# A change to a kernel

A Trainium2 kernel in raw Bass. Each change is traced through the code before it is run; then its result is given, and at the end why.

## The inputs

From the reference program:

~~~python
kernel_name = 'mk_flamingo_gated_d2_seqx_r8_b38d5e'
~~~

The reference program's inputs, by name, type and shape:

~~~text
x: float32 [1, 1024, 128]
ctx_1024: float32 [1, 6404, 128]
mask_BxS2_ik0: int32 [1, 6404]
g_xattn: float32 [2]
g_ffn: float32 [2]
L0_xattn_Wq: float32 [128, 128]
L0_xattn_bq: float32 [128]
L0_xattn_Wk: float32 [128, 128]
L0_xattn_bk: float32 [128]
L0_xattn_Wv: float32 [128, 128]
L0_xattn_bv: float32 [128]
L0_ffn_wf: float32 [128, 128]
L0_ffn_uf: float32 [128, 128]
L0_ffn_bf: float32 [128]
L0_ffn_wi: float32 [128, 128]
L0_ffn_ui: float32 [128, 128]
L0_ffn_bi: float32 [128]
L0_ffn_wc: float32 [128, 128]
L0_ffn_uc: float32 [128, 128]
L0_ffn_bc: float32 [128]
L0_ffn_wo: float32 [128, 128]
L0_ffn_uo: float32 [128, 128]
L0_ffn_bo: float32 [128]
L0_ffn_in_c: float32 [128]
L1_xattn_ln_t_g: float32 [128]
L1_xattn_ln_t_b: float32 [128]
L1_xattn_ln_a_g: float32 [128]
L1_xattn_ln_a_b: float32 [128]
L1_xattn_Wq: float32 [128, 128]
L1_xattn_bq: float32 [128]
L1_xattn_Wk: float32 [128, 128]
L1_xattn_bk: float32 [128]
L1_xattn_Wv: float32 [128, 128]
L1_xattn_bv: float32 [128]
L1_xattn_ln_p_g: float32 [128]
L1_xattn_ln_p_b: float32 [128]
L1_ffn_gate_weight: float32 [32, 128]
L1_ffn_gate_bias: float32 [32]
L1_ffn_w_gate: float32 [32, 128, 64]
L1_ffn_w_up: float32 [32, 128, 64]
L1_ffn_w_down: float32 [32, 64, 128]
L1_ffn_shared_w_gate: float32 [128, 64]
L1_ffn_shared_w_up: float32 [128, 64]
L1_ffn_shared_w_down: float32 [64, 128]
L1_ffn_anchor_w_gate: float32 [16, 128, 32]
L1_ffn_anchor_w_up: float32 [16, 128, 32]
L1_ffn_anchor_w_down: float32 [16, 32, 128]
~~~

## The kernel

This version passes the check below. Parts that the changes do not touch are left out, as marked.

~~~python
import concourse.bass as bass
from concourse import mybir
from concourse.alu_op_type import AluOpType as ALU
from contextlib import ExitStack
F32 = mybir.dt.float32
F16 = mybir.dt.float16
BF16 = mybir.dt.bfloat16
I32 = mybir.dt.int32
ACT = mybir.ActivationFunctionType
AX = mybir.AxisListType
D = 128
NQ = 1024
HALVES = 2
QT = 4
QH = QT * D
NK = 6404
FULL = NK // D
REST = NK - FULL * D
NT = FULL + 1
GRP = 4
NG = 12
TAIL0 = NG * GRP
TAILW = NK - TAIL0 * D
NE, ME = 32, 64
# ... lines 25 to 30 left out
SPLIT = 256.0
# ... lines 32 to 37 left out
LN_EPS = 1e-5
VW = 2 * D
C_F, C_L = 0, D
def build(nc, a):
    ctx = ExitStack()
    with ctx:
        def sb(name, shape, dt=F32):
            return ctx.enter_context(nc.sbuf_tensor(name, shape, dt))
# ... lines 46 to 48 left out
        def sem(name):
            if name not in made:
                made[name] = ctx.enter_context(nc.semaphore(name))
            return made[name]
        ctx_nat = sb("ctx_nat", [128, NT, D])
# ... lines 54 to 61 left out
        ident = sb("ident", [128, 128])
        ident16 = sb("ident16", [128, 128], F16)
# ... lines 64 to 69 stand in the diff
        wT = sb("wT", [128, len(WNAMES), 128])
        W = {n: wT[:, i, :] for i, n in enumerate(WNAMES)}
        wk0 = sb("wk0", [128, 128])
        wq1 = sb("wq1", [128, 128])
        wv1 = sb("wv1", [128, 128])
        gw = p_f[0:NE, 2, 0:D]
        gwT = sb("gwT", [128, NE])
        COLS = ["L0_xattn_bq", "L0_xattn_bk", "L0_ffn_bf", "L0_ffn_bi", "L0_ffn_bc", "L0_ffn_in_c",
# ... lines 78 to 80 left out
        C = {n: cols[:, i:i + 1] for i, n in enumerate(COLS)}
        ROWS = ["L0_xattn_bv", "L0_ffn_bo", "L1_xattn_bv", "L1_xattn_ln_p_g",
                "L1_xattn_ln_p_b"]
        rows = sb("rows", [128, len(ROWS), 128])
        R = {n: rows[:, i, :] for i, n in enumerate(ROWS)}
        gates = sb("gates", [128, 4])
        tg = sb("tg", [128, 4])
# ... lines 88 to 91 left out
        xres = sb("xres", [128, HALVES, QT, D])
        nrm = sb("nrm", [128, QT, D])
        avg = sb("avg", [128, QT, D])
        us = avg[:, 0:3, :]
        den = sb("den", [128, 2, QH])
        scr = sb("scr", [128, QT, D])
        opT = sb("opT", [128, QH])
        gt = sb("gt", [128, 3, QH])
        wraw = p_f[:, 0:2, :].rearrange("p a b -> p (a b)").rearrange("p (n d) -> p n d", d=D)
        rt = gt[:, :, :].rearrange("p a b -> p (a b)")[:, 0:8 * QT * NE].rearrange("p (i t e) -> p i t e", i=8, t=QT)
        junk = h_val[:, :, 0:D]
        qT = gt[:, 0, :]
        opT2 = gt[:, 2, :]
# ... lines 105 to 108 left out
        q_hi = sb("q_hi", [128, HALVES, QH], F16)
        q_lo = sb("q_lo", [128, HALVES, QH], F16)
        aug = sb("aug", [128, HALVES, QH], BF16)
        mx = sb("mx", [128, QT, NG + 1])
        small = sb("small", [128, 64])
        NLN = 12
        lnst = sb("lnst", [128, QT, 6])
        lnmv = sb("lnmv", [128, NLN + 1, QT, 2])
        lnve = sb("lnve", [128, NLN, QT])
        lnrs = sb("lnrs", [128, NLN, QT])
        mhalf = sb("mhalf", [128, NT])
        ck = sb("ck", [128, 8, NT])
# ... lines 121 to 137 left out
        cq = sb("cq", [128, HALVES, QT])
        sco = ps("sco", [128, GRP, 512])
        acc = ps("acc", [128, 2, 512])
        bk = [ps("bk6", [128, 512]), ps("bk7", [128, 512])]
        b6, b7 = bk
        block = ctx.enter_context(nc.Block())
# ... lines 144 to 150 stand in the diff
        def written(ph, side):
            lo, hi = LOOP[ph]
            return range(0, lo) if side == 0 else range(hi, NG)
# ... lines 154 to 168 left out
        CHUNKS = [(0, 12), (12, 24), (24, 36), (36, 50)]
        GROUPS = [(0, 3), (3, 6), (6, 9), (9, 13)]
        @block.sync
        def _(sp):
            cm = a["ctx_1024"].rearrange("a k d -> (a k) d")
            cmain = cm[0:FULL * D, :].rearrange("(p t) d -> p t d", t=FULL)
            for c, (lo, hi) in enumerate(CHUNKS):
                sp.dma_start(ctx_nat[:, lo:hi, :], cmain[:, lo:hi, :]).then_inc(sem(f"in_c{c}"), 16)
            sp.wait_ge(sem("clr"), 1)
            sp.dma_start(ctx_nat[0:REST, FULL, :], cm[FULL * D:NK, :]).then_inc(sem("in_rest"), 16)
# ... lines 179 to 184 stand in the diff
            sp.dma_start(gates[:, 2:4], a["g_ffn"].rearrange("(o d) -> o d", o=1).broadcast_to([128, 2])).then_inc(sem("in_v"), 16)
            sp.dma_start(seg[:, :], a["c_seg"]).then_inc(sem("in_k"), 16)
            sp.dma_start(lt4[:, :], a["c_lt4"]).then_inc(sem("in_k"), 16)
            sp.dma_start(cent[:, :], a["c_cent"]).then_inc(sem("in_u"), 16)
            sp.dma_start(wq1[:, :], a["L1_xattn_Wq"]).then_inc(sem("in_u"), 16)
            sp.dma_start(wv1[:, :], a["L1_xattn_Wv"]).then_inc(sem("in_u"), 16)
# ... lines 191 to 208 left out
            sp.wait_ge(sem("mx"), MX1)
            sp.dma_start(sel, a["c_sel"].rearrange("p (t d) -> p t d", t=MOE_T)).then_inc(sem("in_k"), 16)
            for h in H:
                sp.wait_ge(sem("y_out"), h + 1)
                sp.dma_start(a["out"].rearrange("a (h p t) d -> (a h) p t d", p=128, t=QT)[h], xres[:, h]).then_inc(sem("stored"), 16)
            sp.wait_ge(sem("stored"), 32)
        @block.gpsimd
        def _(pool):
            nc.gpsimd.memset(ctx_nat[:, FULL, :], 0.0)
# ... lines 218 to 223 stand in the diff
            pool.wait_ge(sem("coef0"), 1)
            nc.gpsimd.memset(coef[:, :, 48:49], 1.0).then_inc(sem("coef1"), 1)
            pool.wait_ge(sem("half"), 1)
# ... lines 227 to 246 stand in the diff
                        pool.wait_ge(sem("ht_m"), g - 1)
                    nc.gpsimd.tensor_tensor(pre_t[:, 2, s, 0:n, :], x, bc(6, t0, n), ALU.add).then_inc(sem("prep_m"), 1)
            def add(ph, t, s, n=D, first=False):
                c = NT * ph + t
                pool.wait_ge(sem("exps"), c + 1)
                b = ph % 2
                if first:
                    if ph >= 2:
                        pool.wait_ge(sem("den_ps"), ph - 1)
                    nc.gpsimd.tensor_copy(den[0:n, b, :], p_f[0:n, s, :]).then_inc(sem("added"), 1)
                else:
                    pool.wait_ge(sem("added"), c)
                    nc.gpsimd.tensor_tensor(den[0:n, b, :], den[0:n, b, :], p_f[0:n, s, :], ALU.add).then_inc(sem("added"), 1)
            def main(ph):
                pr = ph == 0
                def trip(g, slot, static):
# ... lines 263 to 269 stand in the diff
                        if static and ph in (1, 2) and i in (5, 13, 15):
                            inv_root(2 + 3 * (ph - 1) + (5, 13, 15).index(i))
                        elif static and ph == 3 and i in (5, 9):
                            inv_root(8 + (5, 9).index(i))
                        if static and ph == 1 and i == 1:
                            pool.wait_ge(sem("prep_split"), NG + 1)
                            pool.wait_ge(sem("prep_m"), NG + 1)
                            nc.gpsimd.memset(ctx_nat[:, 20, ME:D], 0.0)
                            nc.gpsimd.memset(ctx_nat[:, 41, ME:D], 0.0).then_inc(sem("stage_clr"), 1)
                        if static and ph == 2 and i == 4:
                            pool.wait_ge(sem("pv_done"), 2 * NT)
                            pool.wait_ge(sem("added"), 2 * NT + i + 1)
                            nc.gpsimd.memset(stage[2][ME:D, 20, :], 0.0).then_inc(sem("down_clr"), 1)
# ... lines 283 to 293 stand in the diff
                        trip(g, g % 2, True)
                else:
                    for g in written(ph, 0):
                        trip(g, None, True)
                    with pool.Fori(*LOOP[ph]) as g:
# ... lines 299 to 307 left out
            def low(h, t, s):
                pool.wait_ge(sem("hid_hi"), MOE_T * h + t + 1)
                nc.gpsimd.tensor_tensor(p_lo[:, s, :], p_f[:, 2 + s, :], p_hi[:, s, :], ALU.subtract).then_inc(sem("hid_lo"), 1)
# ... lines 311 to 319 left out
            low(1, MOE_T - 1, 0)
        @block.scalar
        def _(act):
            xv = a["x"].rearrange("a (h p t) d -> (a h) p t d", p=128, t=QT)
# ... lines 324 to 340 stand in the diff
                if c == 3:
# ... lines 342 to 358 stand in the diff
                if part == 0:
                    act.wait_ge(sem("t0"), h + 1)
                    nc.scalar.copy(opT[:, :], b6[:, :]).then_inc(sem("t0_sb"), 1)
                    act.wait_ge(sem("q0"), h + 1)
                    nc.scalar.activation(qT[:, :], b7[:, :], ACT.Identity, bias=C["L0_xattn_bq"]).then_inc(sem("q0_sb"), 1)
                else:
# ... lines 365 to 392 stand in the diff
                    nc.scalar.copy(aug[:, ph, :], b6[:, :]).then_inc(sem("aug_hi"), 1)
                else:
# ... lines 395 to 401 stand in the diff
                    gate(h, 0)
                    gate(h, 1)
                elif i == 8:
                    gate(h, 2)
                elif i == 11:
                    act.wait_ge(sem("f_sum"), h + 1)
                    nc.scalar.activation(avg[:, :, :], scr[:, :, :], ACT.Tanh).then_inc(sem("f_tanh"), 1)
# ... lines 409 to 411 left out
                elif i == 21:
                    act.wait_ge(sem("qc_sb"), h + 1)
                    nc.scalar.activation(qm[:, h, :], qg[:, h, :], ACT.Copy, scale=SPLIT, bias=SPLIT).then_inc(sem("qm"), 1)
            def gate(h, i):
                act.wait_ge(sem("gate_ps"), 3 * h + i + 1)
                act.wait_ge(sem("gate_bias"), 1)
# ... lines 418 to 424 stand in the diff
                elif i == 13:
                    act.wait_ge(sem("lg"), h + 1)
                    nc.scalar.activation(rt[:, 0, :, :].rearrange("p a b -> p (a b)"), b6[:, 0:QT * NE], ACT.Tanh, scale=0.5).then_inc(sem("lg_t"), 1)
                elif i == 19:
                    act.wait_ge(sem("cwT"), h + 1)
                    nc.scalar.mul(cw16[0:64, h, :], b6[0:64, :], CW_SCALE).then_inc(sem("cw_hi"), 1)
# ... lines 431 to 434 left out
                    act.wait_ge(sem("pv_done"), c - 3)
                elif ph and t < 3:
                    act.wait_ge(sem("pv_done"), c - 2)
# ... lines 438 to 445 left out
                act.wait_ge(sem("prep_pool"), g + 1)
# ... lines 447 to 458 left out
            def main(ph):
                pr = ph == 0
                def trip(g, slot, static):
                    if ph >= 2:
                        take_away(ph, g)
                    for s in range(GRP):
                        i = g * GRP + s
                        exps(ph, i, s, first=static and g == 0 and (s < 3 or ph == 0))
                        if ph == 3 and (static and 21 <= i < 24 or not static and s < CW):
                            w = i - 21 if static else s
                            t0 = 0 if static else (g - LOOP[3][0] + 1) * CW
# ... lines 470 to 508 left out
            def moe(h):
                def silu(t, s, first=False):
# ... lines 511 to 518 left out
                    nc.scalar.activation(den[:, s, :], sco[:, s, :], ACT.Silu, scale=1.0 / PROD).then_inc(sem("silu"), 1)
                def high(t, s, first=False):
                    c = MOE_T * h + t
                    act.wait_ge(sem("t2"), c + 1)
                    if not first:
                        act.wait_ge(sem("down"), c - 1)
# ... lines 525 to 536 stand in the diff
                    silu(2, 0)
                    high(1, 1, True)
                    with act.Fori(2, MOE_T - 2, 2) as t:
# ... lines 540 to 552 left out
        def _(dve):
            chain = [0]
            V = nc.vector
            def link(ins):
# ... lines 557 to 563 stand in the diff
                for q in range(QT):
# ... lines 565 to 570 stand in the diff
                                           ALU.subtract, ALU.mult)
                if done:
                    last.then_inc(sem(done), 1)
                else:
                    link(last)
            def over(v, n=QT):
                return v.unsqueeze(1).broadcast_to([128, n, v.shape[1]])
            def low(c):
                lo, hi = CHUNKS[c]
                dve.wait_ge(sem("c_hi"), c + 1)
                V.scalar_tensor_tensor(c_val[:, lo:hi, C_L:C_L + D], ctx_nat[:, lo:hi, :], SPLIT,
                                       c_val[:, lo:hi, C_F:C_F + D], ALU.mult, ALU.subtract).then_inc(sem("c_lo"), 1)
                if c == 3:
                    V.scalar_tensor_tensor(c_val[:, FULL, C_L:C_L + D], ctx_nat[:, FULL, :], SPLIT,
                                           c_val[:, FULL, C_F:C_F + D], ALU.mult, ALU.subtract).then_inc(sem("c_lo"), 1)
            def mean(c):
                lo, hi = CHUNKS[c]
                hi = NT if c == 3 else hi
                dve.wait_ge(sem("sum_ps"), c + 1)
                V.tensor_scalar(ck[:, 0, lo:hi], b6[:, lo:hi], -1.0 / (D * SPLIT), None, ALU.mult).then_inc(sem("mean"), 1)
            def query0(h):
                dve.wait_ge(sem("c0"), h + 1)
# ... lines 593 to 638 stand in the diff
                    dve.wait_ge(sem("tg"), 1)
                    link(V.tensor_tensor(scr[:, 0:3, :], us[:, :, :], over(avg[:, 3, :], 3), ALU.mult))
                elif part == 1:
                    link(V.reduce_sum(bcols[:, 0:3], scr[:, 0:3, :], axis=AX.X))
                elif part == 2:
                    link(V.tensor_tensor(bcols[:, 0:3], bcols[:, 0:3], cols[:, 2:5], ALU.add))
                    V.tensor_scalar(bcols[:, 3:4], C["L0_ffn_in_c"], 0.5, None, ALU.mult)
                    V.tensor_scalar(bcols[:, 0:2], bcols[:, 0:2], 0.5, None, ALU.mult).then_inc(sem("gate_bias"), 1)
                else:
                    h = part - 3
                    V.scalar_tensor_tensor(xres[:, h], over(R["L0_xattn_bv"]), tg[:, 0:1], xres[:, h], ALU.mult, ALU.add).then_inc(sem("consts"), 1)
# ... lines 650 to 655 left out
                V.reduce_max(mx[:, j, bass.ds(g, 1)], bank[:, 0:n], axis=AX.X).then_inc(sem("mx"), 1)
# ... lines 657 to 666 left out
            def main(ph):
                pr = ph == 0
                def trip(g, slot, static):
                    for s in range(GRP):
# ... lines 671 to 693 left out
                        if ph == 3 and (static and 21 <= i < 24 or not static and s < CW):
                            w = i - 21 if static else s
                            t0 = 0 if static else (g - LOOP[3][0] + 1) * CW
# ... lines 697 to 721 left out
            def shift(ph, part):
# ... lines 723 to 725 left out
                        dve.wait_ge(sem("mx"), 4 * (NG + 1) * ph)
                    else:
                        dve.wait_ge(sem("mf"), 2 * (NG + 1))
# ... lines 729 to 739 left out
                elif L:
                    dve.wait_ge(sem("m_ps"), ph + 1)
                    V.tensor_tensor(opT[:, :], b6[:, :], qg[:, h, :], ALU.add).then_inc(sem("g1"), 1)
                    dve.wait_ge(sem("q_hi"), ph + 1)
                    V.scalar_tensor_tensor(q_lo[:, h, :], opT[:, :], SPLIT, q_hi[:, h, :], ALU.mult, ALU.subtract).then_inc(sem("q_lo"), 1)
# ... lines 745 to 783 stand in the diff
                elif i == 8:
# ... lines 785 to 788 left out
                    V.scalar_tensor_tensor(opT2[:, :], gt[:, 1, :], 0.5, gt[:, 0, :], ALU.mult, ALU.add).then_inc(sem("cell"), 1)
# ... lines 790 to 804 left out
                elif i == 18:
                    dve.wait_ge(sem("g0"), h + 1)
                    V.tensor_copy(opT[:, :], b6[:, :])
                    V.tensor_scalar(opT2[:, :], b6[:, :], C["L1_xattn_ln_a_g"], None, ALU.mult).then_inc(sem("g0_sb"), 1)
                elif i == 20:
                    dve.wait_ge(sem("qc"), h + 1)
# ... lines 811 to 822 stand in the diff
                    link(V.tensor_tensor(nrm[:, :, :], nrm[:, :, :], over(R["L1_xattn_ln_p_g"]), ALU.mult))
                elif i == 6:
                    link(V.tensor_tensor(nrm[:, :, :], nrm[:, :, :], over(R["L1_xattn_ln_p_b"]), ALU.add))
                    link(V.scalar_tensor_tensor(xres[:, h], nrm[:, :, :], tg[:, 1:2], xres[:, h], ALU.mult, ALU.add))
                elif i == 7:
                    norm_a(9 + 2 * h, xres[:, h])
                elif i == 9:
                    norm_b(9 + 2 * h, xres[:, h], nrm, "n3")
                elif i == 12:
                    dve.wait_ge(sem("x3_hi"), h + 1)
                    V.scalar_tensor_tensor(q_lo[:, h, :], opT[:, :], SPLIT, q_hi[:, h, :], ALU.mult, ALU.subtract).then_inc(sem("x3_lo"), 1)
                elif 14 <= i <= 17:
                    route(h, i - 14)
                elif i == 20:
                    dve.wait_ge(sem("cw_hi"), h + 1)
                    V.scalar_tensor_tensor(cw16[64:128, h, :], b6[0:64, :], CW_SCALE, cw16[0:64, h, :], ALU.mult, ALU.subtract).then_inc(sem("cw_lo"), 1)
# ... lines 839 to 896 left out
            def moe(h):
# ... lines 898 to 930 left out
                dve.wait_ge(sem("y_ps"), h + 1)
# ... lines 932 to 937 stand in the diff
            moe(1)
        @block.tensor
        def _(pe):
            T = nc.tensor
            def transp4(dst, src, done, n=128):
                for q in range(QT):
                    last = T.transpose(dst[0:n, q * D:(q + 1) * D], src[:, q, :], ident[:, :])
# ... lines 945 to 950 stand in the diff
                    for j in range(n):
# ... lines 952 to 961 stand in the diff
                if c:
                    pe.wait_ge(sem("mean"), c)
                for t in range(lo, NT if c == 3 else hi):
                    T.matmul(b6[:, t:t + 1], c_key[:, 0, t, :], ones16[:, :], start=True, stop=False)
                    last = T.matmul(b6[:, t:t + 1], c_key[:, 1, t, :], ones16[:, :], start=False, stop=True)
                last.then_inc(sem("sum_ps"), 1)
            def query0(h, part):
                if part == 0:
                    pe.wait_ge(sem("n0"), h + 1)
                    if h:
                        pe.wait_ge(sem("mean"), 4)
                        pe.wait_ge(sem("cq"), 1)
                    transp4(b6, nrm, "t0")
                    pe.wait_ge(sem("t0_sb"), h + 1)
                    T.matmul(b7[:, :], W["L0_xattn_Wq"], opT[:, :], start=True, stop=True).then_inc(sem("q0"), 1)
                else:
                    pe.wait_ge(sem("q0_sb"), h + 1)
                    for q in range(QT):
# ... lines 980 to 988 stand in the diff
                        for q in (2 * j, 2 * j + 1):
                            last = T.matmul(sco[:, q, 0:n], q_hi[:, 0, q * D:(q + 1) * D],
                                            c_key[:, 0, g * GRP:min(NT, g * GRP + GRP), :].rearrange("p t d -> p (t d)")[:, 0:n],
# ... lines 992 to 1028 stand in the diff
                keys, qs = (c_key[:, 0], q_hi) if ph == 0 else (h_max, qm)
                T.matmul(bank[:, 0:n], qs[:, (ph + 1) % 2, j * D:(j + 1) * D],
                         keys[:, bass.ds(g * GRP, GRP), :].rearrange("p t d -> p (t d)") if n == 512 else
                         keys[:, TAIL0:NT, :].rearrange("p t d -> p (t d)")[:, 0:n],
# ... lines 1033 to 1046 left out
            def pv(ph, t, s, n=D, start=False, stop=False):
                pe.wait_ge(sem("p_low"), NT * ph + t + 1)
                if start and ph >= 2:
                    pe.wait_ge(sem("av_done"), ph - 1)
                val = h_val if ph // 2 else c_val
                out = acc[:, ph % 2, :]
                T.matmul(out, val[0:n, t, C_F:C_F + D], p_hi[0:n, s, :], start=start, stop=False)
                T.matmul(out, val[0:n, t, C_F:C_F + D], p_lo[0:n, s, :], start=False, stop=False)
# ... lines 1055 to 1061 stand in the diff
                else:
                    pe.wait_ge(sem("ht_out"), g + 1)
# ... lines 1064 to 1072 left out
                    pe.wait_ge(sem("q_lo"), 2)
                T.matmul(b6[:, :], ones[:, :], scr[:, :, :].rearrange("p t d -> p (t d)"), start=True,
                         stop=True).then_inc(sem("m_ps"), 1)
            def main(ph):
                pr = ph == 0
# ... lines 1078 to 1115 left out
                def ahead(t):
                    if t == 0:
                        if ph + 1 < 2:
                            pe.wait_ge(sem("aug"), ph + 2)
                        else:
# ... lines 1121 to 1126 stand in the diff
                for g in written(ph, 0):
                    trip(g, (g + 1) % 2, True)
                if pr:
                    with pe.Fori(LOOP[ph][0], LOOP[ph][1] - 1, 2) as g:
# ... lines 1131 to 1154 left out
            def mid(h, i):
                if i == 1:
                    if h == 0:
                        pe.wait_ge(sem("hm_done"), NG)
                    denominators(h)
                elif i == 3:
                    pe.wait_ge(sem("av_done"), h + 1)
                    for q in range(QT):
                        last = T.matmul(b6[:, q * D:(q + 1) * D], opT[:, q * D:(q + 1) * D], W["L0_xattn_Wv"], start=True, stop=True)
                    last.then_inc(sem("o_ps"), 1)
                elif i == 6:
                    pe.wait_ge(sem("n1"), h + 1)
                    transp4(b6, nrm, "nT")
# ... lines 1168 to 1190 left out
                elif i == 20:
                    pe.wait_ge(sem("g0_sb"), h + 1)
                    for q in range(QT):
                        T.matmul(b7[:, q:q + 1], opT[:, q * D:(q + 1) * D], C["L1_xattn_ln_a_b"], start=True, stop=False)
                        T.matmul(b7[:, q:q + 1], qT[:, q * D:(q + 1) * D], C["L1_xattn_bk"], start=False, stop=True)
                    T.matmul(b6[:, :], cent[:, :], opT2[:, :], start=True, stop=True).then_inc(sem("qc"), 1)
            def post(h, i):
                if i == 0:
# ... lines 1199 to 1204 stand in the diff
                        last = T.matmul(b6[:, q * D:(q + 1) * D], opT[:, q * D:(q + 1) * D], wv1[:, :], start=True, stop=True)
                    last.then_inc(sem("o1_ps"), 1)
                elif i == 11:
                    pe.wait_ge(sem("n3"), h + 1)
                    transp4(b6, nrm, "n3T")
                elif i == 12:
                    pe.wait_ge(sem("x3_hi"), h + 1)
                    for q in range(QT):
                        last = T.matmul(b6[:, q * NE:(q + 1) * NE], opT[:, q * D:(q + 1) * D], gwT[:, :], start=True, stop=True)
                    last.then_inc(sem("lg"), 1)
                elif i == 19:
                    pe.wait_ge(sem("coef"), h + 1)
                    transp4(b6, coef, "cwT", 64)
# ... lines 1218 to 1238 left out
                    pe.wait_ge(sem("av_done"), 4)
# ... lines 1240 to 1322 left out
~~~

## The check

Each version is built for the chip and then run in the instruction-level simulator with its race detector on. The run must end, and the outputs must be finite and agree with the reference within bounds. A version can fail by a data race, a semaphore race, a deadlock, NaN or inf, wrong values, a read of memory that it has not written, or a refusal by the build. The simulator fills memory that was never written with NaN and refuses most reads of bytes that still belong to an earlier tile.

## Change 1, to the kernel above

~~~diff
--- before.py
+++ after.py
@@ -64,6 +64,7 @@
         cent = sb("cent", [128, 128])
         ones = sb("ones", [128, 128])
         ones16 = sb("ones16", [128, 1], F16)
+        split_col = sb("split_col", [128, 1])
         augw = sb("augw", [128, 128], BF16)
         WNAMES = ["L0_xattn_Wq", "L0_xattn_Wv", "L0_ffn_wf", "L0_ffn_wi", "L0_ffn_wc", "L0_ffn_wo",
                   "L0_ffn_uo", "L1_xattn_Wk"]
@@ -144,7 +145,7 @@
         H = range(HALVES)
         LOOP = ((4, 10), (6, 11), (6, 11), (6, 12))
         LAG = 2
-        AHEAD = 4
+        AHEAD = 2
         MXP = GRP * (NG + 1)
         MX1 = 3 * MXP
         CW = 3
@@ -179,6 +180,10 @@
             mk = a["mask_BxS2_ik0"].rearrange("a k -> (a k)")
             sp.dma_start(mask_i[:, 0:FULL], mk[0:FULL * D].rearrange("(p t) -> p t", t=FULL)).then_inc(sem("in_m"), 16)
             sp.dma_start(mask_i[0:REST, FULL:NT], mk[FULL * D:NK].rearrange("(p t) -> p t", t=1)).then_inc(sem("in_m"), 16)
+            sp.dma_start(xres[:, 1], a["x"].rearrange("a (h p t) d -> (a h) p t d", p=128, t=QT)[1]).then_inc(sem("in_x1"), 16)
+            for i, n in list(enumerate(WNAMES))[1:]:
+                sp.dma_start(wraw[:, i, :], a[n]).then_inc(sem("in_w"), 16)
+            sp.dma_start(gw[:, :], a["L1_ffn_gate_weight"]).then_inc(sem("in_w"), 16)
             for n in COLS[2:]:
                 sp.dma_start(C[n], a[n].rearrange("(d o) -> d o", o=1)).then_inc(sem("in_v"), 16)
             sp.dma_start(gates[:, 0:2], a["g_xattn"].rearrange("(o d) -> o d", o=1).broadcast_to([128, 2])).then_inc(sem("in_v"), 16)
@@ -218,6 +223,7 @@
             nc.gpsimd.memset(mask_i[:, FULL:NT], 0).then_inc(sem("clr"), 1)
             nc.gpsimd.memset(augw[:, :], PROD / 64.0)
             nc.gpsimd.memset(ones16[:, :], 1.0)
+            nc.gpsimd.memset(split_col[:, :], SPLIT)
             nc.gpsimd.memset(ones[:, :], 1.0).then_inc(sem("set"), 1)
             nc.gpsimd.memset(mhalf[:, :], -0.5).then_inc(sem("half"), 1)
             nc.gpsimd.memset(coef[:, :, :], 0.0).then_inc(sem("coef0"), 1)
@@ -227,20 +233,25 @@
             def inv_root(n):
                 pool.wait_ge(sem("ln_var"), n + 1)
                 nc.gpsimd.tensor_tensor(lnrs[:, n, :], lnve[:, n, :], mhalf[:, 0:QT], ALU.pow).then_inc(sem("ln_inv"), 1)
+            def bc(i, t0, n):
+                return ck[:, i, bass.ds(t0, n)].unsqueeze(2).broadcast_to([128, n, D])
+            def centre(c):
+                lo, hi = CHUNKS[c]
+                hi = NT if c == 3 else hi
+                pool.wait_ge(sem("mean"), c + 1)
+                x = ctx_nat[:, lo:hi, :]
+                nc.gpsimd.tensor_tensor(x, x, bc(0, lo, hi - lo), ALU.add).then_inc(sem("centred"), 1)
             inv_root(0)
             inv_root(1)
+            for c in range(4):
+                centre(c)
             pool.wait_ge(sem("k_var"), 1)
             nc.gpsimd.tensor_tensor(ck[:, 2, :], ck[:, 1, :], mhalf[:, :], ALU.pow).then_inc(sem("k_inv"), 1)
             pool.wait_ge(sem("k_cols"), 1)
-            def bc(i, t0, n):
-                return ck[:, i, bass.ds(t0, n)].unsqueeze(2).broadcast_to([128, n, D])
             def prep(g, t0, n, s, part, first=False):
                 x = ctx_nat[:, bass.ds(t0, n), :]
                 if part == 0:
-                    nc.gpsimd.tensor_tensor(x, x, bc(3, t0, n), ALU.mult).then_inc(sem("pp"), 1)
-                elif part == 1:
-                    pool.wait_ge(sem("pp"), g + 1)
-                    nc.gpsimd.tensor_tensor(x, x, bc(4, t0, n), ALU.add).then_inc(sem("prep_pool"), 1)
+                    nc.gpsimd.tensor_tensor(x, x, bc(3, t0, n), ALU.mult).then_inc(sem("prep_pool"), 1)
                 else:
                     pool.wait_ge(sem("prep_pool"), g + 1)
                     if not first:
@@ -263,7 +274,7 @@
                     for s in range(GRP):
                         i = g * GRP + s
                         add(ph, i, s, first=static and i == 0)
-                        if pr and s < 2 and not (static and g + AHEAD > NG):
+                        if pr and s == 0 and not (static and g + AHEAD > NG):
                             prep(g + AHEAD, (g + AHEAD) * GRP, (NT - TAIL0 if static and g + AHEAD == NG else GRP), None, s)
                         if pr and s == 2:
                             prep(g, g * GRP, GRP, slot, 2, first=static and g < 2)
@@ -283,11 +294,10 @@
                             pool.wait_ge(sem("down_clr"), 1)
                 if pr:
                     for g in range(AHEAD):
-                        for part in range(2):
-                            prep(g, g * GRP, GRP, None, part)
-                    for g in range(4):
+                        prep(g, g * GRP, GRP, None, 0)
+                    for g in range(2):
                         trip(g, g % 2, True)
-                    with pool.Fori(4, NG - AHEAD - 1, 2) as g:
+                    with pool.Fori(2, NG - AHEAD - 1, 2) as g:
                         trip(g, 0, False)
                         trip(g + 1, 1, False)
                     for g in range(NG - AHEAD, NG):
@@ -324,17 +334,11 @@
             act.dma_start(xres[:, 0], xv[0]).then_inc(sem("in_x"), 16)
             act.dma_start(ident[:, :], a["c_ident"]).then_inc(sem("in_id"), 16)
             act.dma_start(wraw[:, 0, :], a[WNAMES[0]]).then_inc(sem("in_q"), 16)
-            act.dma_start(wk0[:, :], a["L0_xattn_Wk"]).then_inc(sem("in_q"), 16)
+            act.dma_start(wk0[:, :], a["L0_xattn_Wk"]).then_inc(sem("in_k0"), 16)
             for n in COLS[:2]:
                 act.dma_start(C[n], a[n].rearrange("(d o) -> d o", o=1)).then_inc(sem("in_b"), 16)
             act.wait_ge(sem("in_id"), 16)
             nc.scalar.copy(ident16[:, :], ident[:, :]).then_inc(sem("id16"), 1)
-            act.wait_ge(sem("wq_ps"), 1)
-            nc.scalar.copy(W[WNAMES[0]], b7[:, 0:D]).then_inc(sem("wq_sb"), 1)
-            for i, n in list(enumerate(WNAMES))[1:]:
-                act.dma_start(wraw[:, i, :], a[n]).then_inc(sem("in_w"), 16)
-            act.dma_start(gw[:, :], a["L1_ffn_gate_weight"]).then_inc(sem("in_w"), 16)
-            act.dma_start(xres[:, 1], xv[1]).then_inc(sem("in_x1"), 16)
             def high(c):
                 lo, hi = CHUNKS[c]
                 act.wait_ge(sem(f"in_c{c}"), 16)
@@ -342,17 +346,17 @@
                     act.wait_ge(sem("in_rest"), 16)
                     nc.scalar.mul(c_val[:, FULL, C_F:C_F + D], ctx_nat[:, FULL, :], SPLIT)
                 nc.scalar.mul(c_val[:, lo:hi, C_F:C_F + D], ctx_nat[:, lo:hi, :], SPLIT).then_inc(sem("c_hi"), 1)
-            def turned(c):
-                for g in range(*GROUPS[c]):
+            def turned(g0, g1):
+                for g in range(g0, g1):
                     n = min(GRP, NT - g * GRP)
                     act.wait_ge(sem("ct_ps"), g + 1)
                     nc.scalar.copy(c_key[:, :, g * GRP:g * GRP + n, :].rearrange("p s t d -> p s (t d)"),
                                    acc[:, g % 2, :].bitcast(F16).rearrange("p (s w) -> p s w", s=2)[:, :, 0:n * D]).then_inc(sem("ct_out"), 1)
             def spread(c):
                 lo, hi = CHUNKS[c]
-                act.wait_ge(sem("mean"), c + 1)
+                act.wait_ge(sem("centred"), c + 1)
                 for t in range(lo, NT if c == 3 else hi):
-                    last = nc.scalar.activation(junk[:, t, :], ctx_nat[:, t, :], ACT.Square, bias=ck[:, 0, t:t + 1],
+                    last = nc.scalar.activation(junk[:, t, :], ctx_nat[:, t, :], ACT.Square,
                                                 accum_out=ck[:, 1, t:t + 1])
                 last.then_inc(sem("spread"), 1)
             def query0(h, part):
@@ -365,28 +369,27 @@
                     act.wait_ge(sem("k0"), h + 1)
                     nc.scalar.mul(q_hi[:, h, :], b6[:, :], SPLIT).then_inc(sem("q_hi"), 1)
             high(0)
+            high(1)
+            act.wait_ge(sem("wq_ps"), 1)
+            nc.scalar.copy(W[WNAMES[0]], b7[:, 0:D]).then_inc(sem("wq_sb"), 1)
             act.wait_ge(sem("in_b"), 32)
             query0(0, 0)
-            high(1)
+            high(2)
+            turned(0, 3)
             query0(0, 1)
-            turned(0)
+            high(3)
+            turned(3, NG + 1)
             act.wait_ge(sem("wT_ps"), 1)
-            nc.scalar.copy(wT[:, 1:8, :].rearrange("p a b -> p (a b)")[:, 0:512], sco[:, 0, :])
-            nc.scalar.copy(wT[:, 1:8, :].rearrange("p a b -> p (a b)")[:, 512:896], sco[:, 1, 0:384])
-            nc.scalar.copy(gwT[:, :], sco[:, 2, 0:NE]).then_inc(sem("wT"), 1)
-            high(2)
-            turned(1)
+            nc.scalar.copy(wT[:, 1:8, :].rearrange("p a b -> p (a b)")[:, 0:512], acc[:, 0, :])
+            nc.scalar.copy(wT[:, 1:8, :].rearrange("p a b -> p (a b)")[:, 512:896], acc[:, 1, 0:384])
+            nc.scalar.copy(gwT[:, :], acc[:, 1, 384:384 + NE]).then_inc(sem("wT"), 1)
             spread(0)
-            high(3)
-            turned(2)
-            spread(1)
-            turned(3)
-            spread(2)
-            spread(3)
+            query0(1, 0)
+            query0(1, 1)
+            for c in range(1, 4):
+                spread(c)
             act.wait_ge(sem("in_v"), 16 * len(COLS))
             nc.scalar.activation(tg[:, :], gates[:, :], ACT.Tanh).then_inc(sem("tg"), 1)
-            query0(1, 0)
-            query0(1, 1)
             def shift(ph):
                 if ph < 2:
                     act.wait_ge(sem("m_ps"), ph + 1)
@@ -395,7 +398,12 @@
                     act.wait_ge(sem("g1"), ph - 1)
                     nc.scalar.mul(q_hi[:, ph % 2, :], opT[:, :], SPLIT).then_inc(sem("q_hi"), 1)
             def mid(h, i):
-                if i == 6:
+                if i == 1:
+                    act.wait_ge(sem("pv_done"), NT * (h + 1))
+                    if h:
+                        act.wait_ge(sem("q_lo"), 3)
+                    nc.scalar.copy(opT[:, :], acc[:, h, :]).then_inc(sem("av_done"), 1)
+                elif i == 6:
                     act.wait_ge(sem("nT"), h + 1)
                     nc.scalar.copy(opT[:, :], b6[:, :]).then_inc(sem("nT_sb"), 1)
                 elif i == 7:
@@ -418,7 +426,14 @@
                 nc.scalar.activation(gt[:, i, :], bk[(i + 1) % 2][:, :], ACT.Tanh, bias=bcols[:, i:i + 1],
                                      scale=0.5 if i < 2 else 1.0).then_inc(sem("gate"), 1)
             def post(h, i):
-                if i == 11:
+                if i == 1:
+                    act.wait_ge(sem("pv_done"), NT * (h + 3))
+                    if h:
+                        act.wait_ge(sem("x3_lo"), 1)
+                    else:
+                        act.wait_ge(sem("q_lo"), 4)
+                    nc.scalar.mul(opT[:, :], acc[:, h, :], C["L1_xattn_ln_a_g"]).then_inc(sem("av_done"), 1)
+                elif i == 11:
                     act.wait_ge(sem("n3T"), h + 1)
                     nc.scalar.copy(opT[:, :], b6[:, :]).then_inc(sem("n3T_sb"), 1)
                     nc.scalar.mul(q_hi[:, h, :], b6[:, :], SPLIT).then_inc(sem("x3_hi"), 1)
@@ -525,12 +540,15 @@
                     elif h:
                         act.wait_ge(sem("down"), MOE_T * h)
                     nc.scalar.copy(p_hi[:, s, :], p_f[:, 2 + s, :]).then_inc(sem("hid_hi"), 1)
+                if h == 0:
+                    post(1, 1)
                 silu(0, 0, True)
                 if h == 0:
                     for t in range(1, MOE_T):
                         silu(t, t % 2, t < 2)
                         high(t - 1, (t - 1) % 2, t <= 2)
-                        post(1, t - 1)
+                        if t != 2:
+                            post(1, t - 1)
                 else:
                     silu(1, 1, True)
                     high(0, 0, True)
@@ -557,7 +575,7 @@
                 chain[0] += 1
                 ins.then_inc(sem("v_chain"), 1)
                 dve.wait_ge(sem("v_chain"), chain[0])
-            def norm(n, src, dst, done):
+            def norm_a(n, src):
                 for q in range(QT):
                     last = V.bn_stats(lnst[:, q, :], src[:, q, :])
                 link(last)
@@ -565,6 +583,7 @@
                     last = V.bn_aggr(lnmv[:, n, q, :], lnst[:, q, :])
                 link(last)
                 V.tensor_scalar(lnve[:, n, :], lnmv[:, n, :, 1], LN_EPS, None, ALU.add).then_inc(sem("ln_var"), 1)
+            def norm_b(n, src, dst, done=None):
                 dve.wait_ge(sem("ln_inv"), n + 1)
                 for q in range(QT):
                     last = V.tensor_scalar(dst[:, q, :], src[:, q, :], lnmv[:, n, q, 0:1], lnrs[:, n, q:q + 1],
@@ -593,46 +612,46 @@
                 V.tensor_copy(cq[:, h, :], b7[:, 0:QT]).then_inc(sem("cq"), 1)
                 dve.wait_ge(sem("q_hi"), h + 1)
                 V.scalar_tensor_tensor(q_lo[:, h, :], b6[:, :], SPLIT, q_hi[:, h, :], ALU.mult, ALU.subtract).then_inc(sem("q_lo"), 1)
-            def first_max(c):
-                for g in range(*GROUPS[c]):
-                    n = 512 if g < NG else TAILW
-                    for j in range(2):
-                        dve.wait_ge(sem("mf_ps"), 2 * g + j + 1)
-                        V.reduce_max(mx[:, 2 * j:2 * j + 2, g], sco[:, 2 * j:2 * j + 2, 0:n], axis=AX.X).then_inc(sem("mf"), 1)
+            def first_max(g):
+                n = 512 if g < NG else TAILW
+                for j in range(2):
+                    dve.wait_ge(sem("mf_ps"), 2 * g + j + 1)
+                    V.reduce_max(mx[:, 2 * j:2 * j + 2, g], sco[:, 2 * j:2 * j + 2, 0:n], axis=AX.X).then_inc(sem("mf"), 1)
             dve.wait_ge(sem("in_x"), 16)
-            norm(0, xres[:, 0], nrm, "n0")
+            norm_a(0, xres[:, 0])
+            norm_b(0, xres[:, 0], nrm, "n0")
             low(0)
             low(1)
-            query0(0)
-            mean(0)
-            first_max(0)
-            mean(1)
-            low(2)
-            low(3)
-            first_max(1)
-            mean(2)
-            mean(3)
-            dve.wait_ge(sem("in_x1"), 16)
-            norm(1, xres[:, 1], nrm, "n0")
             dve.wait_ge(sem("in_m"), 32)
             link(V.tensor_scalar(ck[:, 5, :], mask_i[:, :], 0.0, None, ALU.not_equal))
             V.reduce_max(small[:, 8:9], ck[:, 5, :], axis=AX.X).then_inc(sem("any"), 1)
-            first_max(2)
-            query0(1)
+            query0(0)
+            low(2)
+            low(3)
             dve.wait_ge(sem("any_ps"), 1)
-            link(V.tensor_scalar(small[:, 9:10], b7[:, 4:5], 1.0, None, ALU.min))
+            V.tensor_scalar(small[:, 9:10], b7[:, 4:5], 1.0, None, ALU.min).then_inc(sem("any_sb"), 1)
+            dve.wait_ge(sem("any_sb"), 1)
             link(V.tensor_scalar(small[:, 10:11], small[:, 9:10], -1.0, 1.0, ALU.mult, ALU.add))
             link(V.tensor_scalar(ck[:, 5, :], ck[:, 5, :], small[:, 10:11], None, ALU.max))
             link(V.tensor_scalar(ck[:, 6, :], ck[:, 5, :], 1.0, PEN, ALU.subtract, ALU.mult))
             link(V.tensor_scalar(ck[:, 5, :], ck[:, 5, :], SPLIT, None, ALU.mult))
             V.tensor_tensor(ck[:, 6, :], ck[:, 6, :], ck[:, 5, :], ALU.add)
             V.tensor_scalar(ck[:, 7, :], ck[:, 5, :], SPLIT, 1e30, ALU.subtract, ALU.mult)
-            dve.wait_ge(sem("spread"), 4)
-            V.tensor_scalar(ck[:, 1, :], ck[:, 1, :], 1.0 / D, LN_EPS, ALU.mult, ALU.add).then_inc(sem("k_var"), 1)
-            first_max(3)
-            dve.wait_ge(sem("k_inv"), 1)
-            link(V.tensor_tensor(ck[:, 3, :], ck[:, 2, :], ck[:, 5, :], ALU.mult))
-            V.tensor_tensor(ck[:, 4, :], ck[:, 0, :], ck[:, 3, :], ALU.mult).then_inc(sem("k_cols"), 1)
+            dve.wait_ge(sem("in_x1"), 16)
+            norm_a(1, xres[:, 1])
+            mean(0)
+            for g in range(NG + 1):
+                first_max(g)
+                if g == 0:
+                    norm_b(1, xres[:, 1], nrm, "n0")
+                if g in (3, 6, 9):
+                    mean(g // 3)
+            query0(1)
+            def key_columns():
+                dve.wait_ge(sem("spread"), 4)
+                V.tensor_scalar(ck[:, 1, :], ck[:, 1, :], 1.0 / D, LN_EPS, ALU.mult, ALU.add).then_inc(sem("k_var"), 1)
+                dve.wait_ge(sem("k_inv"), 1)
+                V.tensor_tensor(ck[:, 3, :], ck[:, 2, :], ck[:, 5, :], ALU.mult).then_inc(sem("k_cols"), 1)
             def consts(part):
                 if part == 0:
                     dve.wait_ge(sem("in_u"), 16 * 13)
@@ -745,39 +764,23 @@
                 else:
                     dve.wait_ge(sem("aug_hi"), ph + 1)
                     V.tensor_tensor(aug[64:128, ph, :], b6[64:128, :], aug[64:128, ph, :], ALU.subtract).then_inc(sem("aug"), 1)
-            def average(ph, out):
-                dve.wait_ge(sem("pv_done"), NT * (ph + 1))
-                dve.wait_ge(sem("den_ps"), ph + 1)
-                link(V.reciprocal(out, (b6 if ph // 2 else b7)[:, :]))
-                return V.scalar_tensor_tensor(opT[:, :], acc[:, ph % 2, :], 1.0 / SPLIT, out, ALU.mult, ALU.mult)
-            def norm_a(n, src):
-                for q in range(QT):
-                    last = V.bn_stats(lnst[:, q, :], src[:, q, :])
-                link(last)
-                for q in range(QT):
-                    last = V.bn_aggr(lnmv[:, n, q, :], lnst[:, q, :])
-                link(last)
-                V.tensor_scalar(lnve[:, n, :], lnmv[:, n, :, 1], LN_EPS, None, ALU.add).then_inc(sem("ln_var"), 1)
-            def norm_b(n, src, dst, done=None):
-                dve.wait_ge(sem("ln_inv"), n + 1)
-                for q in range(QT):
-                    last = V.tensor_scalar(dst[:, q, :], src[:, q, :], lnmv[:, n, q, 0:1], lnrs[:, n, q:q + 1],
-                                           ALU.subtract, ALU.mult)
-                if done:
-                    last.then_inc(sem(done), 1)
-                else:
-                    link(last)
             def rows_of(bank):
                 return bank[:, :].rearrange("p (t d) -> p t d", t=QT)
+            def inverse(ph):
+                dve.wait_ge(sem("den_ps"), ph + 1)
+                link(V.reciprocal(small[:, 16:20], (b6 if ph // 2 else b7)[:, 0:QT]))
+            def over_den(bank):
+                link(V.tensor_tensor(scr[:, :, :], rows_of(bank), small[:, 16:20].unsqueeze(2).broadcast_to([128, QT, D]), ALU.mult))
             def mid(h, i):
                 if h == 0 and i in (0, 2, 4, 6, 7):
                     consts({0: 0, 2: 3, 4: 1, 6: 2, 7: 4}[i])
                 elif i == 1:
-                    average(h, opT2[:, :]).then_inc(sem("av_done"), 1)
+                    inverse(h)
                 elif i == 3:
                     dve.wait_ge(sem("o_ps"), h + 1)
                     dve.wait_ge(sem("consts"), h + 1)
-                    link(V.scalar_tensor_tensor(xres[:, h], rows_of(b6), tg[:, 0:1], xres[:, h], ALU.mult, ALU.add))
+                    over_den(b6)
+                    link(V.scalar_tensor_tensor(xres[:, h], scr[:, :, :], tg[:, 0:1], xres[:, h], ALU.mult, ALU.add))
                     norm_a(2 + 3 * h, xres[:, h])
                 elif i == 5:
                     norm_b(2 + 3 * h, xres[:, h], nrm, "n1")
@@ -811,12 +814,17 @@
                     V.tensor_copy(cq[:, h, :], b7[:, 0:QT])
                     V.tensor_scalar(qg[:, h, :], b6[:, :], small[:, 9:10], None, ALU.mult).then_inc(sem("qc_sb"), 1)
             def post(h, i):
-                if i == 1:
-                    link(average(2 + h, opT2[:, :]))
-                    V.tensor_scalar(opT[:, :], opT[:, :], C["L1_xattn_ln_a_g"], C["L1_xattn_ln_a_b"], ALU.mult, ALU.add).then_inc(sem("av_done"), 1)
+                if i == 0 and h == 0:
+                    V.tensor_scalar(avg[:, 0, :], ones[:, :], C["L1_xattn_ln_a_b"], None, ALU.mult).then_inc(sem("shift_rows"), 1)
+                elif i == 1:
+                    inverse(2 + h)
+                    if h == 0:
+                        dve.wait_ge(sem("bias_ps"), 1)
+                        link(V.tensor_tensor(R["L1_xattn_bv"], R["L1_xattn_bv"], b7[:, 0:D], ALU.add))
                 elif i == 3:
                     dve.wait_ge(sem("o1_ps"), h + 1)
-                    link(V.tensor_tensor(scr[:, :, :], rows_of(b6), over(R["L1_xattn_bv"]), ALU.add))
+                    over_den(b6)
+                    link(V.tensor_tensor(scr[:, :, :], scr[:, :, :], over(R["L1_xattn_bv"]), ALU.add))
                     norm_a(8 + 2 * h, scr)
                 elif i == 5:
                     norm_b(8 + 2 * h, scr, nrm)
@@ -932,6 +940,7 @@
                 V.scalar_tensor_tensor(xres[:, h], rows_of(b6), tg[:, 3:4], xres[:, h], ALU.mult, ALU.add).then_inc(sem("y_out"), 1)
             shift(0, 0)
             shift(0, 1)
+            key_columns()
             for ph in range(4):
                 main(ph)
             moe(0)
@@ -945,6 +954,8 @@
                 last.then_inc(sem(done), 1)
             def turn(g):
                 n = min(GRP, NT - g * GRP)
+                c = sum(g >= hi for _, hi in GROUPS)
+                pe.wait_ge(sem("c_lo"), c + 1 if c < 3 else 5)
                 if g >= 2:
                     pe.wait_ge(sem("ct_out"), g - 1)
                 for half, c0 in ((0, C_F), (1, C_L)):
@@ -952,10 +963,6 @@
                         last = T.transpose(acc[:, g % 2, :].bitcast(F16)[:, half * 512 + j * D:half * 512 + (j + 1) * D],
                                            c_val[:, g * GRP + j, c0:c0 + D], ident16[:, :])
                 last.then_inc(sem("ct_ps"), 1)
-            def turns(c):
-                pe.wait_ge(sem("c_lo"), c + 1 if c < 3 else 5)
-                for g in range(*GROUPS[c]):
-                    turn(g)
             def sums(c):
                 lo, hi = CHUNKS[c]
                 pe.wait_ge(sem("ct_out"), GROUPS[c][1])
@@ -980,9 +987,11 @@
                         last = T.matmul(b7[:, q:q + 1], qT[:, q * D:(q + 1) * D], C["L0_xattn_bk"], start=True, stop=True)
                     last.then_inc(sem("c0"), 1)
                     T.matmul(b6[:, :], wk0[:, :], qT[:, :], start=True, stop=True).then_inc(sem("k0"), 1)
-            def first_max(c):
-                for g in range(*GROUPS[c]):
+            def first_max(g):
                     n = 512 if g < NG else TAILW
+                    if g == 0:
+                        pe.wait_ge(sem("q_hi"), 1)
+                    pe.wait_ge(sem("ct_out"), g + 1)
                     for j in range(2):
                         if g:
                             pe.wait_ge(sem("mf"), 2 * g + j - 1)
@@ -992,37 +1001,41 @@
                                             start=True, stop=True)
                         last.then_inc(sem("mf_ps"), 1)
             pe.wait_ge(sem("in_id"), 16)
-            pe.wait_ge(sem("in_q"), 32)
+            pe.wait_ge(sem("in_q"), 16)
             T.transpose(b7[:, 0:D], wraw[:, 0, :], ident[:, :]).then_inc(sem("wq_ps"), 1)
             pe.wait_ge(sem("wq_sb"), 1)
-            pe.wait_ge(sem("in_b"), 32)
             query0(0, 0)
             pe.wait_ge(sem("id16"), 1)
+            turn(0)
+            turn(1)
+            pe.wait_ge(sem("in_k0"), 16)
+            pe.wait_ge(sem("in_b"), 32)
             query0(0, 1)
-            turns(0)
-            pe.wait_ge(sem("in_w"), 16 * len(WNAMES))
-            for i in range(1, len(WNAMES)):
-                T.transpose(sco[:, (i - 1) // 4, ((i - 1) % 4) * D:((i - 1) % 4 + 1) * D], wraw[:, i, :], ident[:, :])
-            T.transpose(sco[:, 2, 0:NE], gw[:, :], ident[0:NE, 0:NE]).then_inc(sem("wT_ps"), 1)
+            for g in range(2, 6):
+                turn(g)
+            pe.wait_ge(sem("set"), 1)
+            pe.wait_ge(sem("any"), 1)
+            pe.wait_ge(sem("cq"), 1)
+            T.matmul(b7[:, 4:5], ones[:, :], small[:, 8:9], start=True, stop=True).then_inc(sem("any_ps"), 1)
             pe.wait_ge(sem("q_lo"), 1)
-            pe.wait_ge(sem("set"), 1)
             sums(0)
-            turns(1)
-            pe.wait_ge(sem("wT"), 1)
-            first_max(0)
-            sums(1)
-            turns(2)
-            first_max(1)
-            sums(2)
-            turns(3)
-            sums(3)
-            query0(1, 0)
-            first_max(2)
-            query0(1, 1)
-            pe.wait_ge(sem("any"), 1)
-            pe.wait_ge(sem("cq"), 2)
-            T.matmul(b7[:, 4:5], ones[:, :], small[:, 8:9], start=True, stop=True).then_inc(sem("any_ps"), 1)
-            first_max(3)
+            for g in range(NG + 1):
+                first_max(g)
+                if g + 6 <= NG:
+                    turn(g + 6)
+                elif g == NG - 5:
+                    pe.wait_ge(sem("ct_out"), NG + 1)
+                    pe.wait_ge(sem("in_w"), 16 * len(WNAMES))
+                    for i in range(1, len(WNAMES)):
+                        T.transpose(acc[:, (i - 1) // 4, ((i - 1) % 4) * D:((i - 1) % 4 + 1) * D], wraw[:, i, :], ident[:, :])
+                    T.transpose(acc[:, 1, 3 * D:3 * D + NE], gw[:, :], ident[0:NE, 0:NE]).then_inc(sem("wT_ps"), 1)
+                if g in (2, 5, 8):
+                    sums(g // 3 + 1)
+                if g == 9:
+                    pe.wait_ge(sem("any_sb"), 1)
+                    query0(1, 0)
+                if g == 11:
+                    query0(1, 1)
             def max_mm(ph, c, g, j, bank, two, static, n=512):
                 if ph or not static or c:
                     pe.wait_ge(sem("mx"), c - 1 if two else c)
@@ -1055,7 +1068,10 @@
                 T.matmul(out, val[0:n, t, C_L:C_L + D], p_hi[0:n, s, :], start=False, stop=stop).then_inc(sem("pv_done"), 1)
             def denominators(ph):
                 pe.wait_ge(sem("added"), NT * (ph + 1))
-                T.matmul((b6 if ph // 2 else b7)[:, :], ones[:, :], den[:, ph % 2, :], start=True, stop=True).then_inc(sem("den_ps"), 1)
+                bank = b6 if ph // 2 else b7
+                for q in range(QT):
+                    last = T.matmul(bank[:, q:q + 1], den[:, ph % 2, q * D:(q + 1) * D], split_col[:, :], start=True, stop=True)
+                last.then_inc(sem("den_ps"), 1)
             def turn_h(g, s, n, m):
                 if m == 0:
                     pe.wait_ge(sem("prep_split"), g + 1)
@@ -1121,6 +1137,7 @@
                             pe.wait_ge(sem("q_lo"), ph + 2)
                     scores(ph + 1, t, t, first=True)
                 if pr:
+                    pe.wait_ge(sem("wT"), 1)
                     pe.wait_ge(sem("aug"), 1)
                     for t in range(3):
                         scores(0, t, t, first=True)
@@ -1199,6 +1216,9 @@
                     if h:
                         pe.wait_ge(sem("cw_lo"), 1)
                     denominators(2 + h)
+                elif i == 1 and h == 0:
+                    pe.wait_ge(sem("shift_rows"), 1)
+                    T.matmul(b7[:, 0:D], avg[:, 0, :], wv1[:, :], start=True, stop=True).then_inc(sem("bias_ps"), 1)
                 elif i == 3:
                     pe.wait_ge(sem("av_done"), 3 + h)
                     for q in range(QT):
~~~

### Trace

1. Hunks, in order.
 - `split_col` [128,1] is added, with a Pool memset before `set`.
 - `AHEAD` goes from 4 to 2.
 - The SP queue takes the loads of `xres[:, 1]`, `wraw` 1 to 7 and `gw`. `wk0` gets its own semaphore, `in_k0`.
 - Pool gains `centre(c)`, which rewrites `ctx_nat` in place (semaphore `centred`). `prep` loses one part and the semaphore `pp`.
 - ACT: the start is reordered; `turned` takes group bounds; the weight transposes move from `sco` to `acc`; `spread` drops its bias. New `mid` 1 and `post` 1 write `opT` from `acc` and increment `av_done`; `post(1, 1)` runs before the first silu of `moe(0)`.
 - DVE: the start is reordered; `key_columns` is new; `average` becomes `inverse` plus `over_den` (`small[:, 16:20]`, `scr`); `shift_rows` and a changed `L1_xattn_bv` row are new.
 - PE: turns, sums and first maxima are interleaved; `denominators` writes four columns; `bias_ps` goes into b7.

2. Can the opening deadlock?
 - PE: `query0(0, 0)`, turns 0 and 1 (`c_lo` 1), `query0(0, 1)`, turns 2 to 5, the `any` matmul, `sums(0)`.
 - ACT: `high(0)`, `high(1)`, wq copy, `query0(0, 0)`, `high(2)`, `turned(0, 3)`. The third `ct_ps` comes from `turn(2)`, which stands behind `query0(0, 1)`; that needs `q0_sb`, already given, and the loads that `in_k0` and `in_b` count.
 - DVE: `low(2)` and `low(3)` need `c_hi` 3 and 4. ACT reaches `high(3)` after `k0`, which needs neither.
 - No cycle.

3. PE loop by hand.
 - g=0: `first_max(0)` needs `q_hi` 1 and `ct_out` 1; `turn(6)` follows.
 - g=2: `sums(1)` needs `mean` 1, done before DVE's loop.
 - g=5: `sums(2)` needs `mean` 2, which DVE gives after its g=3.
 - g=7: `ct_out` 13 is reachable because `turn(12)` was issued at g=6. Transposes 1 to 4 fill `acc[:, 0]`; 5 to 7 and `gw` fill columns 0 to 415 of `acc[:, 1]`, and ACT copies those ranges.
 - g=8: `sums(3)` needs `mean` 3, given after DVE's g=6.
 - g=9: `query0(1, 0)` needs `n0` 2 (DVE's g=0) and `mean` 4 (DVE's g=9). ACT reaches `query0(1, 0)` after `wT` and `spread(0)`.
 - g=12 is the 260-column tail.
 - The loop terminates, and main waits `wT` before `acc` is used again.

4. Can `centre` spoil raw context that is still to be read? `mean(c)` follows `sum_ps`, which follows `ct_out` for all the chunk's groups, which follows `c_lo`, which follows `c_hi`. Both readers of the raw chunk are finished. `spread` waits `centred`, so it squares centred data. The former x·k + (−mean)·k equals (x − mean)·k.

5. Does Pool's loop cover all groups? Preps 0 and 1 come first. Static trips 0 and 1 give 2 and 3. `pool.Fori(2, 9, 2)` runs g = 2, 4, 6, 8, hence trips 2 to 9. Trip 10 gives `prep(12, 48, 3)`; trip 11 gives none. That is thirteen increments of `prep_pool`, in order. `k_cols` comes from `key_columns`, whose `spread` wait ACT meets without needing `prep`.

6. Arithmetic. The denominator matmul gives [128 queries, 1] times 256 per q, matching values scaled by `SPLIT`. The row scale commutes with `Wv`. In `post`, `acc * g` goes through `wv1`, is divided, and gains bv plus b·`wv1`. `avg[:, 0, :]` holds b_d in every column, so `bias_ps` yields that row on all partitions. The values agree.

7. `opT`, newly written by ACT.
 - `mid(1, 1)` waits `q_lo` 3, closing shift 2's use.
 - `post(0, 1)` waits `q_lo` 4.
 - `post(1, 1)` waits `x3_lo` 1, and ACT has passed `lg` 1 in `post(0, 13)`, so PE's read is over too.
 - Moving it before the silu lets a PE wait on `av_done` 4 be met.

8. `av_done` moved from DVE to ACT. What did it carry besides `opT`? The removed `average` read the denominator bank on DVE before that increment, so PE's wait on `av_done` also proved that bank free. In `mid` the denominators are in b7 and `o_ps` goes to b6. The next b7 users shown, the gates, follow `n1` through `nT_sb`, behind `inverse` on DVE. b6's earlier readers in the shifts are covered by `aug` 2 and `q_lo` 3. The `mid` case is covered.

9. The same question in `post`, where the bank differs.
 - `bank = b6 if ph // 2 else b7` puts `denominators(2)` in b6 columns 0 to 3.
 - DVE `post(0, 1)`: `inverse(2)` reads `b6[:, 0:QT]` after `den_ps` 3.
 - PE `post(0, 3)`: `pe.wait_ge(sem("av_done"), 3 + h)`, then matmuls into `b6[:, q * D:(q + 1) * D]`, the first over columns 0 to 127.
 - `av_done` 3 now comes from ACT after `pv_done` 153 and `q_lo` 4. Neither follows `inverse(2)`.
 - `shift_rows` is incremented in DVE's `post(0, 0)`, before the read. `bias_ps` orders PE to DVE only. The reciprocal's `link` raises `v_chain`, which the printed code has only DVE wait on.
 - So no printed direct wait puts the b6 read before the b6 write.

10. Could another wait carry it? PE's `pv` waits `p_low`. The lines that raise `p_low`, and their place relative to `post`, are left out. Step 3 of PE would plausibly wait for tile 3's `p_low`. If DVE raises that before its `post(0, 1)`, it proves nothing about `inverse`. If after, the pair is ordered by accident.

11. Second instance, h=1. `denominators(3)` fills b6, DVE `post(1, 1)` reads it, and PE `post(1, 3)` waits `av_done` 4, which ACT now raises before the first silu. That wait is met very early and again says nothing of DVE. The `moe` lines on DVE and PE that might order them are left out. The Trainium skill's PSUM page says a TensorE write and a VectorE read of one bank and quadrant at once collide with no arbitration, and here the bytes overlap as well.

12. The rest.
 - `small[:, 16:20]` is written and linked on DVE.
 - `split_col` is covered by `set` and by the later `added`.
 - `ones` reaches DVE through `any_ps`, after PE's wait on `set`.
 - `wv1` reaches PE through `shift_rows`, behind DVE's `in_u` wait.
 - `in_w` counts seven weights plus `gw`, which is eight.
 - The gain passed to `nc.scalar.mul` is a [128,1] operand, which ACTIVATE's scale may be.

13. Weighing. Start-up, values and the `mid` path hold. The exposed place is b6 in `post`: the wait that protected DVE's read moved to an engine that never touches that bank. Only unseen lines could restore the order, and they would have to do so twice. The forecast is a data race on b6 between the reciprocal and the `o1_ps` matmuls, with moderate confidence.

Verdict before the run: it fails with a data race (chance of passing: 40 in 100).

### Result

The version failed with a data race.

~~~text
PsumBankConflict: PSUM bank conflict (core 0): PE WRITE(bk6) and the earlier DVE READ(bk6) both use PSUM bank 6, partitions 0-31, and nothing orders them: the earlier instruction is DVE instruction #581 and engine PE is only synchronized with DVE instructions through #580.
Prior Instruction I-3281 : DVE Reciprocal wait:S[den_ps]>=3 out=[dt.float32@small_set+16:[[64, 128], [1, 4]]] in=[dt.float32@bk6_set:[[512, 128], [1, 4]]]  update:S[v_chain]++1
Current Instruction I-6186 :  PE Matmult wait:S[av_done]>=3 out=[dt.float32@bk6_set:[[512, 128], [1, 128]]] in=[dt.float32@wv1_set:[[128, 128], [1, 128]], dt.float32@opT_set:[[512, 128], [1, 128]]] start_tensor_calc=True stop_tensor_calc=True tile_size=(128, 128) tile_position=(0, 0) 
~~~

## Trying a fix

Steps 9 and 11. I-3281, DVE #581, is `inverse(2)`; I-6186 is the `o1_ps` matmul whose `av_done` 3 now comes from ACT. The fix gives PE a count from the reciprocal, for both halves. Separately, `over_den` at step 3 overwrites `scr` before `consts(1)` sums it at step 4.

~~~diff
--- before.py
+++ after.py
@@ -658,5 +658,4 @@
                     dve.wait_ge(sem("tg"), 1)
                     link(V.tensor_tensor(scr[:, 0:3, :], us[:, :, :], over(avg[:, 3, :], 3), ALU.mult))
-                elif part == 1:
                     link(V.reduce_sum(bcols[:, 0:3], scr[:, 0:3, :], axis=AX.X))
                 elif part == 2:
@@ -769,10 +768,11 @@
             def inverse(ph):
                 dve.wait_ge(sem("den_ps"), ph + 1)
-                link(V.reciprocal(small[:, 16:20], (b6 if ph // 2 else b7)[:, 0:QT]))
+                V.reciprocal(small[:, 16:20], (b6 if ph // 2 else b7)[:, 0:QT]).then_inc(sem("den_inv"), 1)
+                dve.wait_ge(sem("den_inv"), ph + 1)
             def over_den(bank):
                 link(V.tensor_tensor(scr[:, :, :], rows_of(bank), small[:, 16:20].unsqueeze(2).broadcast_to([128, QT, D]), ALU.mult))
             def mid(h, i):
-                if h == 0 and i in (0, 2, 4, 6, 7):
-                    consts({0: 0, 2: 3, 4: 1, 6: 2, 7: 4}[i])
+                if h == 0 and i in (0, 2, 6, 7):
+                    consts({0: 0, 2: 3, 6: 2, 7: 4}[i])
                 elif i == 1:
                     inverse(h)
@@ -1222,4 +1222,5 @@
                 elif i == 3:
                     pe.wait_ge(sem("av_done"), 3 + h)
+                    pe.wait_ge(sem("den_inv"), 3 + h)
                     for q in range(QT):
                         last = T.matmul(b6[:, q * D:(q + 1) * D], opT[:, q * D:(q + 1) * D], wv1[:, :], start=True, stop=True)
~~~

`den_inv` rises once per `inverse`, phases 0 to 3 in order, so PE's counts 3 and 4 follow the two b6 reads. The removed `average` already imposed that order, so a deadlock is unlikely. Summing in part 0 leaves `scr` free before `mid(0, 3)` and keeps the gate biases right. Left-out uses of `small` and `bcols`, and the unseen `moe` lines, remain the risk. Chance of passing: 76 in 100.

The patched version passed the check.

The pass confirms that the race is gone and that the two added waits do not deadlock; the patched version was not run on a chip. It is a cure that gives up no part of the change: PE waits only for the read of the bank it overwrites. The `scr` hunks rest on `mid`'s steps running in numerical order, in calls that are left out, and no run tested them alone. The printed code shows no further place to mend.

## Why change 1 failed

The rule comes from the message, which demands an order between engines in one bank and partitions. Before the change, DVE's `average` read the bank and DVE itself raised `av_done` afterwards, so PE's wait also proved that read finished; now ACT raises `av_done`, and nothing that ACT waits for there follows the reciprocal. The skill page on PSUM says a TensorE write and a VectorE read at once in one bank and quadrant raise a hardware error with wrong data, so on a chip the kernel can end with an error and wrong values if the two overlap (not run).

The trace in hindsight. The forecast was right, and step 9 decided it. Step 6's "The values agree" is false, and so is step 13 where it says that the values and the `mid` path hold. `consts(0)` in `mid(0, 0)` leaves a product in `scr[:, 0:3, :]`, the new `over_den(b6)` in `mid(0, 3)` overwrites `scr`, and `consts(1)` in `mid(0, 4)` then sums the overwritten rows into `bcols`, the bias of the gates (taking `mid`'s steps in numerical order; the calls are left out). The check stopped at the race, so no run reported this second fault; the patched version takes the sum inside `consts(0)`, before `over_den`. Step 13 is also false where it says that the new engine never touches that bank: ACT copies b6 in `mid(h, 6)` and `post(h, 11)`. What counts is that ACT's increment of `av_done` does not follow DVE's read.

Step 10 guessed about `p_low` from left-out lines. The message settles it for the first half: no other wait carried the order. Step 8's claim about the gates and shifts also leaned partly on left-out lines; the patched version adds no wait in PE's `mid` and passes, which agrees with that claim. Step 11's "says nothing of DVE" is too wide: ACT's `post(1, 1)` waits for `x3_lo` 1, which DVE raises, but that count comes before the read at h=1 and does not cover it. Step 11's second instance, at h=1, was not reached by the failing run. In the patched version `den_inv` 4 orders that pair too.

To carry over. When a semaphore increment moves to another engine, list every read or write of the old engine that its waiters relied on, including reads of a PSUM bank that the waiter next overwrites, and check that some other wait now covers each.
